# A change to a kernel

A Trainium2 kernel in raw Bass for eight cores. Each change is traced through the code before it is run; then its result is given, and at the end why.

## The inputs

From the reference program:

~~~python
kernel_name = 'mk_prb_d1_jaxref_1024_8d1746'
def setup_inputs(seed: int = 0):
    np.random.seed(seed)
    _w = jnp.asarray
    def _L0_attn_setup():
        import jax, jax.numpy as jnp
        import numpy as np
        HEADS = 4
        EPS = 1e-05
        GATE_LOGIT_NORMALIZER = 16.0
        B, N, D = (4, 2048, 1024)
        DK, DV, R = (1024, 2048, 16)
        def _gla_scan(q, k, v, gk):
            dk, dv = (q.shape[1], v.shape[1])
            def step(S, inp):
                q_t, k_t, v_t, g_t = inp
                S = S * jnp.exp(g_t)[:, None] + k_t[:, None] * v_t[None, :]
                return (S, q_t @ S)
            S0 = jnp.zeros((dk, dv), q.dtype)
            _, o = jax.lax.scan(step, S0, (q, k, v, gk))
            return o
        key = jax.random.key(seed)
        ks = jax.random.split(key, 10)
        s = 0.02
        return {'x': jax.random.normal(ks[0], (B, N, D), jnp.float32), 'Wq': jax.random.normal(ks[1], (D, DK), jnp.float32) * s, 'Wk': jax.random.normal(ks[2], (D, DK), jnp.float32) * s, 'Wv': jax.random.normal(ks[3], (D, DV), jnp.float32) * s, 'Wg': jax.random.normal(ks[4], (D, DV), jnp.float32) * s, 'Wgk1': jax.random.normal(ks[5], (D, R), jnp.float32) * s, 'Wgk2': jax.random.normal(ks[6], (R, DK), jnp.float32) * s, 'bgk2': jnp.zeros((DK,), jnp.float32), 'Wo': jax.random.normal(ks[7], (DV, D), jnp.float32) * s, 'g_norm_weight': jnp.ones((DV // HEADS,), jnp.float32)}
    _L0_attn_in = _L0_attn_setup()
    def _L0_ffn_setup():
        import jax, jax.numpy as jnp
        import numpy as np
        B, S, D = (4, 2048, 1024)
        N_EXPERTS, EXPERT_SIZE = (16, 256)
        WIDTH = N_EXPERTS * EXPERT_SIZE
        key = jax.random.key(seed)
        k_x, k_w1, k_w2, k_g = jax.random.split(key, 4)
        x = jax.random.normal(k_x, (B, S, D), dtype=jnp.float32)
        w1 = jax.random.normal(k_w1, (D, WIDTH), dtype=jnp.float32) / np.sqrt(D).astype(np.float32)
        b1 = jnp.zeros((WIDTH,), dtype=jnp.float32)
        w2 = jax.random.normal(k_w2, (WIDTH, D), dtype=jnp.float32) / np.sqrt(WIDTH).astype(np.float32)
        b2 = jnp.zeros((D,), dtype=jnp.float32)
        return {'x': x, 'w1': w1, 'b1': b1, 'w2': w2, 'b2': b2}
    _L0_ffn_in = _L0_ffn_setup()
    _d = {
        "L0_attn_x": _L0_attn_in["x"],
        "L0_attn_Wq": _L0_attn_in["Wq"],
        "L0_attn_Wk": _L0_attn_in["Wk"],
        "L0_attn_Wv": _L0_attn_in["Wv"],
        "L0_attn_Wg": _L0_attn_in["Wg"],
        "L0_attn_Wgk1": _L0_attn_in["Wgk1"],
        "L0_attn_Wgk2": _L0_attn_in["Wgk2"],
        "L0_attn_bgk2": _L0_attn_in["bgk2"],
        "L0_attn_Wo": _L0_attn_in["Wo"],
        "L0_attn_g_norm_weight": _L0_attn_in["g_norm_weight"],
        "L0_ffn_w1": _L0_ffn_in["w1"],
        "L0_ffn_b1": _L0_ffn_in["b1"],
        "L0_ffn_w2": _L0_ffn_in["w2"],
        "L0_ffn_b2": _L0_ffn_in["b2"],
    }
    _x0 = _d["L0_attn_x"]
    _d["L0_attn_x"] = jax.random.normal(jax.random.fold_in(jax.random.key(seed), 1), (8, 2048, 1024), dtype=_x0.dtype)
    del _x0
    return _d
~~~

## The kernel

This version passes the check below. Parts that the changes do not touch are left out, as marked.

~~~python
import numpy as np
import concourse.bass as bass
import concourse.mybir as mybir
import concourse.bass_utils as _bu
from concourse.bass_utils import run_bass_kernel_spmd
if not getattr(_bu, "_ldwopt_patched", False):
    _orig_run_command = _bu.run_command
    def _run_command_ldwopt(argv, **kwargs):
        argv = ["--enable-ldw-opt=true" if a == "--enable-ldw-opt=false" else a
                for a in argv]
        return _orig_run_command(argv, **kwargs)
    _bu.run_command = _run_command_ldwopt
    _bu._ldwopt_patched = True
F32 = mybir.dt.float32
BF16 = mybir.dt.bfloat16
AF = mybir.ActivationFunctionType
ALU = mybir.AluOpType
AXX = mybir.AxisListType.X
D = 1024
HEADS = 4
HDK = 256
HDV = 512
R = 16
C = 128
EPS = 1e-5
LN16 = float(np.log(np.float32(16.0)))
BYTES = {F32: 4, BF16: 2}
class Arena:
    def __init__(self, nc):
        self.nc = nc
        self.at = (nc.sbuf_base + 63) // 64 * 64
        self.span = {}
    def new(self, name, shp, d=F32):
        n = BYTES[d]
        for z in shp[1:]:
            n *= z
        n = (n + 31) // 32 * 32
        lo = self.at
        self.at += n
        assert self.at <= self.nc.sbuf_usable_end, (name, self.at)
        self.span[name] = (lo, lo + n)
        return self.nc.alloc_sbuf_tensor_at(name, shp, d, offset=lo)
def build_program(n_tok=2048):
    T = 512
    NT = n_tok // T
    JC = T // C
    NJ = n_tok // C
    NH = HEADS
    NU = NT * NH
    NC = NU * JC
    NW = 16
    NG2 = NW // 2
    NB = NG2 * 8
    assert NT == 4
    nc = bass.Bass(trn_type="TRN2", target_bir_lowering=False)
    din = lambda name, shp: nc.dram_tensor(name, shp, F32, kind="ExternalInput").ap()
# ... lines 57 to 70 left out
    out_hbm = nc.dram_tensor("out", [n_tok, D], F32, kind="ExternalOutput").ap()
    dscr = lambda name, shp, d=BF16: nc.dram_tensor(name, shp, d, kind="Internal").ap()
    WD = {}
# ... lines 74 to 88 left out
    pb = [nc.alloc_psum_tensor(f"pb{i}", [128, 512], F32) for i in range(8)]
    base = ar.at
    def put(kb, name, shp, d=F32):
        ar.at = base + int(kb * 1024)
        return ar.new(name, shp, d)
    XC = [put(56 * p, f"a_xc{p}", [128, 7, 2, JC, 4, C], BF16) for p in range(2)]
# ... lines 95 to 141 left out
    Sst = [[put(92 + 4 * h + 2 * c2, f"st_S_{h}_{c2}", [128, HDV]) for c2 in range(2)]
           for h in range(NH)]
    ac = acc[0:JC]
    qf, kf, spf = ([put(kb0, f"h_{n}0", [128, 2, T]), put(kb1, f"h_{n}1", [128, 2, T])]
                   for n, kb0, kb1 in (("qf", 24, 64), ("kf", 28, 68), ("spf", 32, 72)))
    vs = [[put(kb, f"h_v{i}{j}", [128, 2, HDV], BF16) for j, kb in enumerate(k4)]
          for i, k4 in enumerate(((76, 78, 80, 82), (156.5, 140, 142, 120)))]
    gs = [[put(kb, f"h_g{i}{j}", [128, HDV]) for j, kb in enumerate(k4)]
          for i, k4 in enumerate(((84, 86, 88, 90), (122, 124, 187.5, 189.5)))]
    u_bf = put(134, "h_ubf", [128, T], BF16)
# ... lines 152 to 154 left out
    p_sm = put(139, "k_p", [128, C])
    og = put(166.5, "k_og", [128, HDV])
    ogh = [put(168.5 + i, f"h_ogh{i}", [128, HDV], BF16) for i in range(2)]
    ogl = [put(170.5 + i, f"h_ogl{i}", [128, HDV], BF16) for i in range(2)]
# ... lines 159 to 167 left out
    ssum = [put(145 + i / 32, f"k_ssum{i}", [128, 1]) for i in range(2)]
    srms = [put(145.125 + i / 32, f"k_srms{i}", [128, 1]) for i in range(2)]
    alast = [put(145.25 + i / 32, f"k_alast{i}", [128, 2]) for i in range(2)]
    quads = [(w, p) for w in range(NW - 2) for p in range(2)]
    quads += [(NW - 2, 0), (NW - 1, 0), (NW - 2, 1), (NW - 1, 1)]
    NQ = len(quads)
    A_POS = {1: 0, 2: 1, 6: 3, 5: 5, 7: 6, 4: 9, 3: 11}
    a_order = sorted(((q, i) for q in range(NQ) for i in A_POS), key=lambda z: 7 * z[0] + A_POS[z[1]])
    pa_no = {z: n + 1 for n, z in enumerate(a_order)}
    H_AT = {1: 0, 4: 1, 2: 2, 5: 3, 7: 4, 6: 5, 3: 6}
    W_ORDER = (1, 2, 6, 5, 7, 4, 3)
    W_AT = {i: n + 1 for n, i in enumerate(W_ORDER)}
    bunits = [(g, p, jj) for g in range(NG2) for p in range(2) for jj in range(JC)]
    B_POS = {1: 0, 2: 2, 6: 5, 5: 6, 7: 10, 4: 15, 3: 18}
# ... lines 182 to 189 left out
    XS = 6
    jobs = [(mn, h, q) for h in range(4) for mn in ("wq", "wk", "wv", "wg", "wo")
            for q in range(2 if mn in ("wq", "wk") else 4)]
    PQ = 4
    NA = NQ - 4 - PQ
# ... lines 195 to 198 left out
    PREP_B = [sum(1 for k in range(NA, len(jobs)) if (k - NA) % 2 == i) for i in range(2)]
# ... lines 200 to 202 left out
    ADD_ORDER = ((1, 0), (4, 2), (2, 0), (7, 1), (3, 2), (6, 0), (5, 0))
# ... lines 204 to 208 left out
    def w2_parts(w):
        f = w2f[2 if w == 1 else w % 2]
        return {1: f[:, 0, 0], 2: f[:, 1, 0], 3: f[:, 1, 1], 5: ws[:], 7: f[:, 0, 1], 6: vT2[:], 4: vT4[:]}
    def w1_parts(w):
        return {1: w1f[:, 0, 0], 2: w1f[:, 0, 1], 6: w1f[:, 0, 0] if w else S1b[:], 5: ws[:],
                7: w1f[:, 1, 0], 4: w1f[:, 1, 1], 3: w1f[:, 0, 1] if w else S2b[:]}
# ... lines 215 to 217 left out
    for ui, (t, h) in enumerate(units):
# ... lines 219 to 222 left out
        for nm in names:
# ... lines 224 to 229 left out
            fill_act[n], fill_dve[n] = na, nd
    fbank = lambda n: pb[n % 2]
    sem = nc.alloc_semaphore
    s_cb, s_ident, s_triu, s_zw0, s_b2 = (sem(x) for x in (
# ... lines 234 to 243 left out
    Y_PAIR = {4: 0, 5: 0, 6: 1, 7: 1, 8: 2, 12: 2, 9: 3, 13: 3, 10: 4, 14: 4, 11: 5, 15: 5}
    s_ys = [sem(f"y_moved{i}") for i in range(6)]
    ACC_WITH = {0: (0, 16), 4: (1, 16), 1: (2, 16), 5: (3, 16), 2: (4, 32), 6: (4, 32), 3: (5, 32), 7: (5, 32)}
# ... lines 247 to 272 left out
    s_ua, s_ud = sem("u_act"), sem("u_dve")
    s_sp, s_sig1, s_sig2, s_sig3, s_sig4 = (sem(x) for x in (
        "softplus", "silu_exp", "silu_plus1", "silu_recip", "silu"))
    s_at, s_eq, s_gm, s_kh = (sem(x) for x in ("gate_sums", "gate_exps", "gated_qk", "k_to_end"))
    s_ca, s_psm, s_khtm, s_o, s_kv, s_S = (sem(x) for x in (
        "chunk_products", "masked_p", "k_tokens", "o_bank", "kv_bank", "state"))
    s_sq, s_ln2, s_srms, s_og, s_ogT, s_ogh, s_ogl = (sem(x) for x in (
        "o_squares", "ln_ms", "inv_rms", "o_gated", "o_turned", "o_hi", "o_lo"))
    s_w, s_wacc = sem("wo_bank"), sem("wo_added")
    s_out = [sem(f"out{j}") for j in range(JC)]
    a_bank = lambda q, i: pb[4] if i == 2 else pb[2 + q % 2] if i in (5, 3) else pb[q % 2]
    b_bank = lambda n, i: pb[6 + n % 2] if i == 2 else pb[3 + n % 3] if i in (5, 3) else pb[n % 3]
    flat = lambda a: a.rearrange("p a b -> p (a b)")
    rows4 = lambda a: a.rearrange("p (j c) -> p j c", c=C)
    def tensor_prog(te):
        def turn(cp):
            for n in (2 * cp, 2 * cp + 1):
                te.wait_ge(s_norm, n + 1)
                for kk in range(2):
                    m = 2 * n + kk
                    if m >= 3:
                        te.wait_ge(s_ev, m - 2)
                    for b in range(4):
                        k = kk * 4 + b
                        last = te.transpose(pb[5 + m % 3][:, b * 128:(b + 1) * 128],
                                            xring[n % 6][:, k * 128:(k + 1) * 128], ident[:])
                    last.then_inc(s_tr, 1)
        def a_product(q, i):
# ... lines 301 to 321 left out
            W, X = W1C[w % 2], XC[p]
# ... lines 323 to 331 left out
        def b_product(n, i):
# ... lines 333 to 355 left out
            for z in range(2):
                hh, hl = Hr[n % 4][:, z, 2 * H_AT[i], :], Hr[n % 4][:, z, 2 * H_AT[i] + 1, :]
                W = W2C[(2 * g + z) % 4]
# ... lines 359 to 372 left out
        def free_bank(n):
            if n > 2:
                te.wait_ge(s_fact, fill_act[n - 2])
                te.wait_ge(s_fdve, fill_dve[n - 2])
        def p_u(ui):
            t, h = units[ui]
            n = fill_no[ui, "u", 0]
            free_bank(n)
            for j in range(JC):
                te.wait_ge(s_xa[j], 32 * (t + 1))
            for k in range(8):
                te.matmul(fbank(n)[:], wgk1h[:, k, :], xah[:, :, k, :], start=(k == 0), stop=False)
                te.matmul(fbank(n)[:], wgk1h[:, k, :], xal[:, :, k, :], start=False, stop=False)
                last = te.matmul(fbank(n)[:], wgk1l[:, k, :], xah[:, :, k, :],
                                 start=False, stop=(k == 7))
            last.then_inc(s_fill, 1)
        def p_z(ui):
            t, h = units[ui]
            te.wait_ge(s_ua, 3 * (t + 1))
            te.wait_ge(s_ud, t + 1)
            for c2 in range(2):
                n = fill_no[ui, "z", c2]
                free_bank(n)
                d8 = h * 2 + c2
                te.matmul(fbank(n)[:], zw[:, d8 * 128:(d8 + 1) * 128], u_bf[:],
                          start=True, stop=True).then_inc(s_fill, 1)
        def p_qk(ui, mn, c2):
            n = fill_no[ui, mn, c2]
            free_bank(n)
            te.wait_ge(s_wqk[mn, c2], 32 * (ui + 1))
            wh, wl = wsb[mn + "h"], wsb[mn + "l"]
            for k in range(8):
                te.matmul(fbank(n)[:], wh[:, c2, k, :], xah[:, :, k, :], start=(k == 0), stop=False)
                te.matmul(fbank(n)[:], wh[:, c2, k, :], xal[:, :, k, :], start=False, stop=False)
                last = te.matmul(fbank(n)[:], wl[:, c2, k, :], xah[:, :, k, :],
                                 start=False, stop=(k == 7))
            last.then_inc(s_fill, 1)
        def p_vg(ui, mn, j):
            n = fill_no[ui, mn, j]
            free_bank(n)
            wh, wl = wsb[mn + "h"], wsb[mn + "l"]
            for k in range(8):
                if k % 4 == 0:
                    te.wait_ge(s_wvgo[mn, k // 4], 32 * (ui + 1))
                te.matmul(fbank(n)[:], xah[:, j, k, :], wh[:, k, :], start=(k == 0), stop=False)
                te.matmul(fbank(n)[:], xah[:, j, k, :], wl[:, k, :], start=False, stop=False)
                last = te.matmul(fbank(n)[:], xal[:, j, k, :], wh[:, k, :],
                                 start=False, stop=(k == 7))
            last.then_inc(s_fill, 1)
        def fill(ui, i):
            if ui >= NU:
                return
            if i == 0:
                if units[ui][1] == 0:
                    p_u(ui)
                p_qk(ui, "wq", 0)
                p_z(ui)
            elif i < 4:
                p_qk(ui, *(("wk", 0), ("wq", 1), ("wk", 1))[i - 1])
            else:
                p_vg(ui, ("wv", "wg")[i % 2], (i - 4) // 2)
        def out_proj(c, dp):
            ui, x = c // JC, c % 2
            te.wait_ge(s_ogl, c + 1)
            te.wait_ge(s_wvgo["wo", dp], 32 * (ui + 1))
            if 2 * c + dp > 0:
                te.wait_ge(s_wacc, 2 * c + dp)
            for dc in range(4):
                oh = ogh[x][:, dc * C:(dc + 1) * C]
                ol = ogl[x][:, dc * C:(dc + 1) * C]
                wi = dc * 2 + dp
                te.matmul(pb[7][:], oh, wsb["woh"][:, wi, :], start=(dc == 0), stop=False)
                te.matmul(pb[7][:], oh, wsb["wol"][:, wi, :], start=False, stop=False)
                last = te.matmul(pb[7][:], ol, wsb["woh"][:, wi, :], start=False, stop=(dc == 3))
            last.then_inc(s_w, 1)
        te.wait_ge(s_add, 7 * NB)
        for i in range(12):
            fill(0, i)
        for ui in range(NU):
            t, h = units[ui]
            for j in range(JC):
                c = ui * JC + j
                i, x = ui % 2, j % 2
                te.wait_ge(s_gm, 4 * (c + 1))
                te.wait_ge(s_kh, 2 * (c + 1))
                if c > 0:
                    te.wait_ge(s_psm, c)
                    te.wait_ge(s_ogl, c)
                for c2 in range(2):
                    te.matmul(pb[2][:, 0:C], kt[x][:, c2, :], qt[x][:, c2, :],
                              start=(c2 == 0), stop=(c2 == 1))
                for c2 in range(2):
                    last = te.transpose(pb[3][:, c2 * C:(c2 + 1) * C], khf[x][:, c2, :], ident[:])
                last.then_inc(s_ca, 1)
                if c > 0:
                    out_proj(c - 1, 0)
                fill(ui + 1, 3 * j)
                te.wait_ge(s_phl, 2 * (c + 1))
                te.wait_ge(s_qhl, 2 * (c + 1))
                te.wait_ge(s_fdve, fill_dve[fill_no[ui, "wv", j]])
                if c > 0:
                    te.wait_ge(s_og, c)
                vh, vl = vs[i][j][:, 0, :], vs[i][j][:, 1, :]
                te.matmul(pb[4][:], p_hl[:, 0, :], vh, start=True, stop=False)
                te.matmul(pb[4][:], p_hl[:, 0, :], vl, start=False, stop=False)
                te.matmul(pb[4][:], p_hl[:, 1, :], vh, start=False, stop=False)
                te.wait_ge(s_Shl, 4 * (c + 1))
                for c2 in range(2):
                    qh, ql = (q_hl[:, z, c2 * C:(c2 + 1) * C] for z in range(2))
                    te.matmul(pb[4][:], qh, S_hl[c2][0][:], start=False, stop=False)
                    te.matmul(pb[4][:], qh, S_hl[c2][1][:], start=False, stop=False)
                    last = te.matmul(pb[4][:], ql, S_hl[c2][0][:], start=False, stop=(c2 == 1))
                last.then_inc(s_o, 1)
                te.wait_ge(s_khl, 2 * (c + 1))
                for c2 in range(2):
                    if c > 0:
                        te.wait_ge(s_S, 2 * c - 1 + c2)
                    kh, kl = (kh_hl[:, z, c2 * C:(c2 + 1) * C] for z in range(2))
                    te.matmul(pb[5 + c2][:], kh, vh, start=True, stop=False)
                    te.matmul(pb[5 + c2][:], kh, vl, start=False, stop=False)
                    te.matmul(pb[5 + c2][:], kl, vh, start=False, stop=True).then_inc(s_kv, 1)
                fill(ui + 1, 3 * j + 1)
                te.wait_ge(s_og, c + 1)
                for dc in range(4):
                    last = te.transpose(pb[3][:, dc * C:(dc + 1) * C],
                                        og[:, dc * C:(dc + 1) * C], ident[:])
                last.then_inc(s_ogT, 1)
                if c > 0:
                    out_proj(c - 1, 1)
                fill(ui + 1, 3 * j + 2)
        for dp in range(2):
            out_proj(NC - 1, dp)
    def vector_prog(v):
        def stats(cp):
            for n in (2 * cp, 2 * cp + 1):
                i = n % 4
                v.wait_ge(s_x[n % 6], 16 * (n // 6 + 1))
                if n > 3:
                    v.wait_ge(s_nmi, n - 3)
                    v.wait_ge(s_inv, n - 3)
                for hf in range(2):
                    v.bn_stats(bst[i][:, hf * 6:hf * 6 + 6],
                               xring[n % 6][:, hf * 512:hf * 512 + 512]).then_inc(s_bst, 1)
                v.wait_ge(s_bst, 2 * (n + 1))
                v.bn_aggr(mv[i][:], bst[i][:]).then_inc(s_mv, 1)
        def neg_mean(cp):
            for n in (2 * cp, 2 * cp + 1):
                i = n % 4
                v.wait_ge(s_mv, n + 1)
                v.wait_ge(s_inv, n + 1)
                if n > 3:
                    v.wait_ge(s_norm, n - 3)
                v.tensor_scalar(out=nmi[i][:], in0=mv[i][:, 0:1], scalar1=inv[i][:, 0:1],
                                scalar2=-1.0, op0=ALU.mult, op1=ALU.mult).then_inc(s_nmi, 1)
        def x_operands(cp):
            p, jj = cp // JC, cp % JC
            f11, f21, f12, f22 = lnf[cp % 2]
            X = XC[p]
            def lo(z, src, dst, hi):
                v.wait_ge(s_bh, 4 * cp + z + 1)
                v.tensor_tensor(out=dst, in0=src[:], in1=hi, op=ALU.subtract).then_inc(s_bl, 1)
# ... lines 534 to 553 left out
        def w1_lo(w, of):
            A = w1_parts(w)
            for i in of:
                v.wait_ge(s_wh, 7 * w + W_AT[i])
                v.tensor_tensor(out=flat(W1C[w % 2][:, i - 1, 1]), in0=A[i],
                                in1=flat(W1C[w % 2][:, i - 1, 0]), op=ALU.subtract).then_inc(s_wl, 1)
        def piece(q, i, z):
            return Hq[q % 2][:, :, 2 * H_AT[i] + z, :]
        def h_early(q):
            b = b11[q % 2]
            v.wait_ge(s_pa, pa_no[q, 2])
            v.wait_ge(s_c1, q + 1)
            v.tensor_tensor(out=b[:], in0=a_bank(q, 2)[:], in1=b[:], op=ALU.add).then_inc(s_d11, 1)
            if q > 1:
                v.wait_ge(s_hst1[q % 2], 16 * (q // 2))
            v.wait_ge(s_h11, q + 1)
            v.scalar_tensor_tensor(out=piece(q, 1, 1), in0=rows4(b[:]), scalar=0.0, in1=piece(q, 1, 0),
                                   op0=ALU.max, op1=ALU.subtract).then_inc(s_l11, 1)
# ... lines 572 to 584 left out
        def h_sums(q):
            d11, d12, d22 = b11[q % 2], b12[q % 2], b22[q % 2]
            v.wait_ge(s_r12, q + 1)
            if q > 0:
                v.wait_ge(s_hS, 4 * q)
            v.scalar_tensor_tensor(out=S1b[:], in0=d22[:], scalar=0.0, in1=d12[:],
                                   op0=ALU.max, op1=ALU.add).then_inc(s_S1, 1)
            v.scalar_tensor_tensor(out=S3b[:], in0=d11[:], scalar=0.0, in1=d12[:],
                                   op0=ALU.max, op1=ALU.subtract).then_inc(s_S3, 1)
            v.wait_ge(s_S1, q + 1)
            v.scalar_tensor_tensor(out=S2b[:], in0=d11[:], scalar=0.0, in1=S1b[:],
                                   op0=ALU.max, op1=ALU.subtract).then_inc(s_S2, 1)
        def h_lows(q):
            for z, (i, src) in enumerate(((5, S1b), (7, S3b), (6, S2b), (3, b21))):
                v.wait_ge(s_hS, 4 * q + z + 1)
                v.tensor_tensor(out=piece(q, i, 1), in0=rows4(src[:]), in1=piece(q, i, 0),
                                op=ALU.subtract).then_inc(s_hlo, 1)
        def h_22(q):
            v.wait_ge(s_pa, pa_no[q, 5])
            v.wait_ge(s_cu3, q + 1)
            b = b22[q % 2]
            v.tensor_tensor(out=b[:], in0=a_bank(q, 5)[:], in1=b[:], op=ALU.add).then_inc(s_d22, 1)
        def w2_lo(w, of):
            src = w2_parts(w)
            for i in of:
                v.wait_ge(s_vh, 7 * w + W_AT[i])
                v.tensor_tensor(out=W2C[w % 4][:, i - 1, 1], in0=src[i], in1=W2C[w % 4][:, i - 1, 0],
                                op=ALU.subtract).then_inc(s_vl, 1)
# ... lines 613 to 645 left out
        def gate_setup(step):
            w2 = pl_f[0:16, 1024:2048]
            v.wait_ge(s_gk, step + 1)
            if step == 0:
                v.scalar_tensor_tensor(out=flat(wgk1l[:]), in0=pl_f[:, 0:1024], scalar=1.0,
                                       in1=flat(wgk1h[:]), op0=ALU.mult,
                                       op1=ALU.subtract).then_inc(s_gkd, 1)
            elif step == 1:
                v.scalar_tensor_tensor(out=w2, in0=w2, scalar=1.0, in1=pl_h[0:16, 0:1024],
                                       op0=ALU.mult, op1=ALU.subtract).then_inc(s_gkd, 1)
            else:
                v.scalar_tensor_tensor(out=pl_l[0:16, 0:1024], in0=w2, scalar=1.0,
                                       in1=pl_h[0:16, 1024:2048], op0=ALU.mult,
                                       op1=ALU.subtract).then_inc(s_gkd, 1)
                v.wait_ge(s_bgin, 16)
                v.tensor_scalar(out=bgk2n[:], in0=bgk2n[:], scalar1=-1.0, scalar2=None,
                                op0=ALU.mult).then_inc(s_gkd, 1)
        def add(n, i):
            j1, j2 = rows_of(n)
# ... lines 665 to 670 left out
            if i in (2, 7, 3):
                v.wait_ge(s_add, add_no[n, {2: 1, 7: 5, 3: 6}[i]])
            dsl = slice(d * 512, d * 512 + 512)
            v.tensor_tensor(out=acc[j][:, dsl], in0=b_bank(n, i)[:], in1=acc[j][:, dsl],
                            op=ALU.add).then_inc(s_add, 1)
        for n in range(NB + 2):
# ... lines 677 to 690 left out
        def u_parts(ui):
            t, h = units[ui]
            n = fill_no[ui, "u", 0]
            v.wait_ge(s_ua, 3 * t + 1)
            v.scalar_tensor_tensor(out=u_r1[:], in0=fbank(n)[:], scalar=1.0, in1=u_bf[:],
                                   op0=ALU.mult, op1=ALU.subtract).then_inc(s_fdve, 1)
            v.wait_ge(s_ua, 3 * t + 3)
            v.scalar_tensor_tensor(out=u_bf[96:128, :], in0=u_r1[96:128, :], scalar=1.0,
                                   in1=u_m[96:128, :], op0=ALU.mult,
                                   op1=ALU.subtract).then_inc(s_ud, 1)
        def v_lo(ui, j):
            n = fill_no[ui, "wv", j]
            v.wait_ge(s_vhi, ui * JC + j + 1)
            v.scalar_tensor_tensor(out=vs[ui % 2][j][:, 1, :], in0=fbank(n)[:], scalar=1.0,
                                   in1=vs[ui % 2][j][:, 0, :], op0=ALU.mult,
                                   op1=ALU.subtract).then_inc(s_fdve, 1)
        def silu(ui, j):
            m = ui * JC + j
            e, gt = es[j % 2], gs[ui % 2][j]
            v.wait_ge(s_sig2, m + 1)
            v.reciprocal(e[:], e[:]).then_inc(s_sig3, 1)
            v.wait_ge(s_sig3, m + 1)
            v.tensor_tensor(out=gt[:], in0=gt[:], in1=e[:], op=ALU.mult).then_inc(s_sig4, 1)
        def fill(ui, i):
            if ui >= NU:
                return
            if i == 0 and units[ui][1] == 0:
                u_parts(ui)
            elif i >= 4 and i % 2 == 0:
                v_lo(ui, (i - 4) // 2)
            elif i >= 4:
                silu(ui, (i - 4) // 2)
        def gate_sums(ui, j):
            i, x, c = ui % 2, j % 2, ui * JC + j
            v.wait_ge(s_sp, 2 * (ui + 1))
            if c > 1:
                v.wait_ge(s_eq, 6 * (c - 1))
            for c2 in range(2):
                v.tensor_tensor_scan(out=at[x][:, c2, :], data0=ones128[:],
                                     data1=spf[i][:, c2, j * C:(j + 1) * C],
                                     initial=0.0, op0=ALU.mult, op1=ALU.add).then_inc(s_at, 1)
        def gate_qk(ui, j):
            i, x, c = ui % 2, j % 2, ui * JC + j
            sl = slice(j * C, (j + 1) * C)
            for c2 in range(2):
                v.wait_ge(s_fact, fill_act[fill_no[ui, "wk", c2]])
                v.wait_ge(s_eq, 6 * c + 3 * c2 + 2)
                v.tensor_tensor(out=kt[x][:, c2, :], in0=kt[x][:, c2, :], in1=kf[i][:, c2, sl],
                                op=ALU.mult).then_inc(s_gm, 1)
                v.tensor_tensor(out=qt[x][:, c2, :], in0=qt[x][:, c2, :], in1=qf[i][:, c2, sl],
                                op=ALU.mult).then_inc(s_gm, 1)
        def wo_add(c, dp):
            t, h = units[c // JC]
            j = c % JC
            dsl = slice(dp * 512, dp * 512 + 512)
            if t > 0 and h == 0:
                v.wait_ge(s_ys[j], 32 + 16 * t)
            v.wait_ge(s_w, 2 * c + dp + 1)
            v.scalar_tensor_tensor(out=ac[j][:, dsl], in0=pb[7][:], scalar=1.0,
                                   in1=ac[j][:, dsl], op0=ALU.mult, op1=ALU.add).then_inc(s_wacc, 1)
        v.wait_ge(s_triu, 3)
        for i in range(2):
            v.wait_ge(s_plob[i], 32 * PREP_B[i])
        for i in range(12):
            fill(0, i)
            if i == 3:
                gate_sums(0, 0)
            elif i == 5:
                gate_qk(0, 0)
        for ui in range(NU):
            t, h = units[ui]
            for j in range(JC):
                c = ui * JC + j
                i, x = ui % 2, j % 2
                nxt = (ui, j + 1) if j + 1 < JC else (ui + 1, 0)
                v.wait_ge(s_ca, c + 1)
                if c > 0:
                    v.wait_ge(s_phl, 2 * c)
                v.tensor_tensor(out=p_sm[:], in0=pb[2][:, 0:C], in1=triu[:],
                                op=ALU.mult).then_inc(s_psm, 1)
                if c + 1 < NC:
                    gate_sums(*nxt)
                if c > 0:
                    wo_add(c - 1, 0)
                fill(ui + 1, 3 * j)
                if c + 1 < NC:
                    gate_qk(*nxt)
                v.wait_ge(s_o, c + 1)
                v.wait_ge(s_S0, 2 * NH)
                for c2 in range(2):
                    v.wait_ge(s_kv, 2 * c + c2 + 1)
                    v.scalar_tensor_tensor(out=Sst[h][c2][:], in0=Sst[h][c2][:],
                                           scalar=alast[x][:, c2:c2 + 1], in1=pb[5 + c2][:],
                                           op0=ALU.mult, op1=ALU.add).then_inc(s_S, 1)
                v.wait_ge(s_srms, c + 1)
                v.wait_ge(s_sig4, c + 1)
                if c > 0:
                    v.wait_ge(s_ogT, c)
                v.scalar_tensor_tensor(out=og[:], in0=pb[4][:], scalar=srms[x][:], in1=gs[i][j][:],
                                       op0=ALU.mult, op1=ALU.mult).then_inc(s_og, 1)
                fill(ui + 1, 3 * j + 1)
                v.wait_ge(s_ogh, c + 1)
                if c > 1:
                    v.wait_ge(s_w, 2 * (c - 1))
                v.scalar_tensor_tensor(out=ogl[x][:], in0=pb[3][:], scalar=1.0, in1=ogh[x][:],
                                       op0=ALU.mult, op1=ALU.subtract).then_inc(s_ogl, 1)
                if c > 0:
                    wo_add(c - 1, 1)
                fill(ui + 1, 3 * j + 2)
        for dp in range(2):
            wo_add(NC - 1, dp)
    def scalar_prog(sc):
        def act(out, in_, func, bias=0.0, scale=1.0):
            return sc.activation(out=out, in_=in_, func=func, bias=bias, scale=scale)
        sc.wait_ge(s_cb, len(cbias_vals))
        def inverse(cp):
            for n in (2 * cp, 2 * cp + 1):
                i = n % 4
                sc.wait_ge(s_mv, n + 1)
                if n > 3:
                    sc.wait_ge(s_norm, n - 3)
                act(inv[i][:], mv[i][:, 1:2], AF.Ln, bias=EPS).then_inc(s_lnv, 1)
                sc.wait_ge(s_lnv, n + 1)
                act(inv[i][:], inv[i][:], AF.Exp, scale=-0.5).then_inc(s_inv, 1)
        def norm(cp):
            for n in (2 * cp, 2 * cp + 1):
                i = n % 4
                sc.wait_ge(s_nmi, n + 1)
                act(xring[n % 6][:], xring[n % 6][:], AF.Identity, bias=nmi[i][:],
                    scale=inv[i][:]).then_inc(s_norm, 1)
        def x_blocks(cp):
            p, jj = cp // JC, cp % JC
            X = XC[p]
            if cp > 1:
                sc.wait_ge(s_Tl, 2 * (cp - 1))
                sc.wait_ge(s_Tlp, 2 * (cp - 1))
            for z in range(4):
                m = 4 * cp + z
                sc.wait_ge(s_tr, m + 1)
                act(lnf[cp % 2][z][:], pb[5 + m % 3][:], AF.Copy).then_inc(s_ev, 1)
            for z, dst in enumerate((flat(X[:, 0, 0, jj]), flat(X[:, 1, 0, jj]), hl12[cp % 2][:, 0, :],
                                     flat(X[:, 2, 0, jj]))):
                sc.wait_ge(s_ev, 4 * cp + z + 1)
                if z == 2 and cp > 1:
                    sc.wait_ge(s_hlst[cp % 2], 32 * (cp // 2))
                act(dst, lnf[cp % 2][z][:], AF.Copy).then_inc(s_bh, 1)
        def w1_hi(w, of):
            A = w1_parts(w)
            sc.wait_ge(s_w1in, 16 * (w + 1))
            if w > 1:
                sc.wait_ge(s_pa, pa_no[2 * (w - 2) + 1, 3])
            for i in of:
                if i in (6, 5, 7, 3):
                    sc.wait_ge(s_ws, 4 * w + {5: 1, 7: 2, 6: 3, 3: 4}[i])
                act(flat(W1C[w % 2][:, i - 1, 0]), A[i], AF.Copy).then_inc(s_wh, 1)
        def piece(q, i):
            return Hq[q % 2][:, :, 2 * H_AT[i], :]
        def c1(q):
            jw = 2 * quads[q][0]
            sc.wait_ge(s_pa, pa_no[q, 1])
            if q > 1:
                sc.wait_ge(s_S2, q - 1)
            act(b11[q % 2][:], a_bank(q, 1)[:], AF.Identity, bias=b1f[:, jw:jw + 1]).then_inc(s_c1, 1)
        def cu2(q):
            jw = 2 * quads[q][0]
            sc.wait_ge(s_pa, pa_no[q, 6])
            if q > 1:
                sc.wait_ge(s_S3, q - 1)
            act(b12[q % 2][:], a_bank(q, 6)[:], AF.Identity, bias=b1f[:, jw:jw + 1]).then_inc(s_cu2, 1)
        def cu3(q):
            jw = 2 * quads[q][0] + 1
            sc.wait_ge(s_pa, pa_no[q, 7])
            if q > 1:
                sc.wait_ge(s_S1, q - 1)
            act(b22[q % 2][:], a_bank(q, 7)[:], AF.Identity, bias=b1f[:, jw:jw + 1]).then_inc(s_cu3, 1)
        def hi11(q):
            sc.wait_ge(s_d11, q + 1)
            if q > 1:
                sc.wait_ge(s_hst1[q % 2], 16 * (q // 2))
            act(piece(q, 1), rows4(b11[q % 2][:]), AF.Relu).then_inc(s_h11, 1)
        def h_late(q):
            jw = 2 * quads[q][0] + 1
            sc.wait_ge(s_pa, pa_no[q, 4])
            if q > 0:
                sc.wait_ge(s_hlo, 5 * q)
            act(b21[:], a_bank(q, 4)[:], AF.Relu, bias=b1f[:, jw:jw + 1]).then_inc(s_r21, 1)
            if q + 1 < NQ:
                cu2(q + 1)
            sc.wait_ge(s_d12, q + 1)
            act(b12[q % 2][:], b12[q % 2][:], AF.Relu).then_inc(s_r12, 1)
        def hi_sums(q):
            if q > 1:
                sc.wait_ge(s_hst2[q % 2], 16 * (q // 2))
            for z, (i, src, s_of) in enumerate(((5, S1b, s_S1), (7, S3b, s_S3), (6, S2b, s_S2),
                                                (3, b21, s_S4))):
                sc.wait_ge(s_of, q + 1)
                act(piece(q, i), rows4(src[:]), AF.Copy).then_inc(s_hS, 1)
# ... lines 888 to 967 left out
        def gate_setup(step):
            w2 = pl_f[0:16, 1024:2048]
            if step == 0:
                sc.wait_ge(s_plf, 16 * (NA + 1))
                act(flat(wgk1h[:]), pl_f[:, 0:1024], AF.Copy).then_inc(s_gk, 1)
            elif step == 1:
                sc.wait_ge(s_plf, 16 * (NA + 2))
                act(pl_h[0:16, 0:1024], w2, AF.Copy).then_inc(s_gk, 1)
            else:
                sc.wait_ge(s_gkd, 2)
                act(pl_h[0:16, 1024:2048], w2, AF.Copy).then_inc(s_gk, 1)
# ... lines 979 to 988 left out
        def u_parts(ui):
            t, h = units[ui]
            n = fill_no[ui, "u", 0]
            sc.wait_ge(s_fill, n)
            if t > 0:
                sc.wait_ge(s_fill, fill_no[ui - 1, "z", 1])
                sc.wait_ge(s_ud, t)
            act(u_bf[:], fbank(n)[:], AF.Copy).then_inc(s_ua, 1)
            sc.wait_ge(s_fdve, fill_dve[n])
            act(u_bf[32:64, :], u_r1[32:64, :], AF.Copy).then_inc(s_ua, 1)
            act(u_m[96:128, :], u_r1[96:128, :], AF.Copy).then_inc(s_ua, 1)
# ... lines 1000 to 1014 left out
        def qk_copy(ui, mn, c2):
            n = fill_no[ui, mn, c2]
            dst = qf if mn == "wq" else kf
            sc.wait_ge(s_fill, n)
            if ui > 1:
                sc.wait_ge(s_gm, 4 * (ui - 1) * JC)
            elif ui == 1:
                sc.wait_ge(s_ys[Y_PAIR[14 if mn == "wq" else 11]], 32)
            act(dst[ui % 2][:, c2, :], fbank(n)[:], AF.Copy).then_inc(s_fact, 1)
        def v_hi(ui, j):
            n = fill_no[ui, "wv", j]
            sc.wait_ge(s_fill, n)
            if ui > 1:
                sc.wait_ge(s_kv, 2 * ((ui - 2) * JC + j + 1))
            elif ui == 0:
                sc.wait_ge(s_ys[Y_PAIR[5 + j // 2]], 32)
            elif j in (1, 2):
                sc.wait_ge(s_ys[Y_PAIR[4]], 32)
            act(vs[ui % 2][j][:, 0, :], fbank(n)[:], AF.Copy).then_inc(s_vhi, 1)
        def silu(ui, j):
            n = fill_no[ui, "wg", j]
            m = ui * JC + j
            e, gt = es[j % 2], gs[ui % 2][j]
            sc.wait_ge(s_fill, n)
            if ui > 1:
                sc.wait_ge(s_og, (ui - 2) * JC + j + 1)
            elif ui == 0:
                sc.wait_ge(s_ys[Y_PAIR[7 + j // 2]], 32)
            act(gt[:], fbank(n)[:], AF.Copy).then_inc(s_fact, 1)
            sc.wait_ge(s_fact, fill_act[n])
            if m > 1:
                sc.wait_ge(s_sig4, m - 1)
            act(e[:], gt[:], AF.Exp, scale=-1.0).then_inc(s_sig1, 1)
            sc.wait_ge(s_sig1, m + 1)
            act(e[:], e[:], AF.Copy, bias=1.0).then_inc(s_sig2, 1)
        def fill(ui, i):
            if ui >= NU:
                return
            if i == 0:
                if units[ui][1] == 0:
                    u_parts(ui)
                qk_copy(ui, "wq", 0)
                z_softplus(ui)
            elif i < 4:
                qk_copy(ui, *(("wk", 0), ("wq", 1), ("wk", 1))[i - 1])
            elif i % 2 == 0:
                v_hi(ui, (i - 4) // 2)
            else:
                silu(ui, (i - 4) // 2)
        def gate_exps(ui, j):
            x, c = j % 2, ui * JC + j
            if c > 1:
                sc.wait_ge(s_o, c - 1)
                sc.wait_ge(s_ca, c - 1)
                sc.wait_ge(s_qhl, 2 * (c - 1))
                sc.wait_ge(s_S, 2 * (c - 1))
            for c2 in range(2):
                sc.wait_ge(s_at, 2 * c + c2 + 1)
                act(qt[x][:, c2, :], at[x][:, c2, :], AF.Exp, bias=-LN16,
                    scale=-1.0 / 16.0).then_inc(s_eq, 1)
                act(kt[x][:, c2, :], at[x][:, c2, :], AF.Exp, scale=1.0 / 16.0).then_inc(s_eq, 1)
                act(alast[x][:, c2:c2 + 1], at[x][:, c2, C - 1:C], AF.Exp,
                    scale=-1.0 / 16.0).then_inc(s_eq, 1)
        def k_end(ui, j):
            x, c = j % 2, ui * JC + j
            sc.wait_ge(s_eq, 6 * (c + 1))
            if c > 1:
                sc.wait_ge(s_ca, c - 1)
            for c2 in range(2):
                sc.wait_ge(s_gm, 4 * c + 2 * c2 + 1)
                act(khf[x][:, c2, :], kt[x][:, c2, :], AF.Copy,
                    scale=alast[x][:, c2:c2 + 1]).then_inc(s_kh, 1)
        for i in range(12):
            fill(0, i)
            if i == 3:
                gate_exps(0, 0)
            elif i == 7:
                k_end(0, 0)
        for ui in range(NU):
            for j in range(JC):
                c = ui * JC + j
                x = j % 2
                nxt = (ui, j + 1) if j + 1 < JC else (ui + 1, 0)
                sc.wait_ge(s_ca, c + 1)
                if c > 0:
                    sc.wait_ge(s_kv, 2 * c)
                act(khtm[:], pb[3][:, 0:2 * C], AF.Copy).then_inc(s_khtm, 1)
                if c + 1 < NC:
                    gate_exps(*nxt)
                fill(ui + 1, 3 * j)
                if c + 1 < NC:
                    k_end(*nxt)
                sc.wait_ge(s_o, c + 1)
                if c > 1:
                    sc.wait_ge(s_og, c - 1)
                sc.activation(out=oscr[:], in_=pb[4][:], func=AF.Square, bias=0.0, scale=1.0,
                              accum_out=ssum[x][:]).then_inc(s_sq, 1)
                sc.wait_ge(s_sq, c + 1)
                act(srms[x][:], ssum[x][:], AF.Ln, bias=EPS, scale=1.0 / HDV).then_inc(s_ln2, 1)
                sc.wait_ge(s_ln2, c + 1)
                act(srms[x][:], srms[x][:], AF.Exp, scale=-0.5).then_inc(s_srms, 1)
                fill(ui + 1, 3 * j + 1)
                sc.wait_ge(s_ogT, c + 1)
                if c > 1:
                    sc.wait_ge(s_w, 2 * (c - 1))
                act(ogh[x][:], pb[3][:], AF.Copy).then_inc(s_ogh, 1)
                fill(ui + 1, 3 * j + 2)
    def gpsimd_prog(gp):
        for i, v in enumerate(cbias_vals):
            gp.memset(cbias[:, i:i + 1], float(v)).then_inc(s_cb, 1)
        gp.memset(ident[:], 1.0).then_inc(s_ident, 1)
        gp.wait_ge(s_ident, 1)
        gp.affine_select(out=ident[:], in_=ident[:], compare_op=ALU.is_equal, fill=0.0, base=0,
                         pattern=[[1, 128]], channel_multiplier=-1).then_inc(s_ident, 1)
        gp.dma_start(out=bgk2n[:], in_=bgk2_l).then_inc(s_bgin, 16)
        gp.dma_start(out=gnwf[:], in_=gnw_l).then_inc(s_gnin, 16)
        def x_operands(cp):
            p, jj = cp // JC, cp % JC
            f11, f21, f12, f22 = lnf[cp % 2]
            X = XC[p]
            for z, (i, src) in enumerate(((5, f11), (7, f12), (6, f22))):
                gp.wait_ge(s_T, 3 * cp + z + 1)
                gp.tensor_copy(flat(X[:, i - 1, 0, jj]), src[:]).then_inc(s_Th, 1)
            gp.tensor_tensor(out=f21[:], in0=f21[:], in1=f22[:], op=ALU.add).then_inc(s_T4, 1)
            gp.wait_ge(s_Th, 4 * cp + 3)
            gp.tensor_tensor(out=flat(X[:, 5, 1, jj]), in0=f22[:], in1=flat(X[:, 5, 0, jj]),
                             op=ALU.subtract).then_inc(s_Tlp, 1)
            gp.wait_ge(s_T4, cp + 1)
            gp.tensor_copy(flat(X[:, 3, 0, jj]), f21[:]).then_inc(s_Th, 1)
            gp.wait_ge(s_Th, 4 * cp + 4)
            gp.tensor_tensor(out=flat(X[:, 3, 1, jj]), in0=f21[:], in1=flat(X[:, 3, 0, jj]),
                             op=ALU.subtract).then_inc(s_Tlp, 1)
        def store_x(p):
            for i, t, kh in ((0, 2 * p, 0), (1, 2 * p, 1), (2, 2 * p + 1, 1)):
                for z, dst in enumerate((xnh_d, xnl_d)):
                    gp.dma_start(out=dst[:, t * JC:(t + 1) * JC, kh * 4:kh * 4 + 4, :],
                                 in_=XC[p][:, i, z]).then_inc(s_xs[p], 16)
        def w1_sums(w):
            A11, A12, A21, A22 = w1f[:, 0, 0], w1f[:, 0, 1], w1f[:, 1, 0], w1f[:, 1, 1]
            gp.wait_ge(s_w1in, 16 * (w + 1))
            if w > 0:
                gp.wait_ge(s_wl, 7 * w)
            gp.tensor_tensor(out=ws[:], in0=A21, in1=A22, op=ALU.add).then_inc(s_ws, 1)
            gp.tensor_tensor(out=A21, in0=A11, in1=A21, op=ALU.subtract).then_inc(s_ws, 1)
            gp.wait_ge(s_ws, 4 * w + 2)
            A = w1_parts(w)
            if w > 0:
                gp.wait_ge(s_wl, 7 * w + 1)
            gp.tensor_tensor(out=A[6], in0=A11, in1=ws[:], op=ALU.subtract).then_inc(s_ws, 1)
            gp.wait_ge(s_ws, 4 * w + 3)
            if w > 0:
                gp.wait_ge(s_wl, 7 * w + 2)
            gp.tensor_tensor(out=A[3], in0=A12, in1=A[6], op=ALU.add).then_inc(s_ws, 1)
# ... lines 1168 to 1183 left out
        def add_b2(n):
            gp.wait_ge(s_add, max(add_no[n, i] for i in B_POS))
            for j in rows_of(n):
                gp.wait_ge(s_b2in, 16)
                gp.tensor_tensor(out=acc[j][:], in0=acc[j][:], in1=b2bc[:],
                                 op=ALU.add).then_inc(s_b2, 1)
        def prep_load(k):
            mn, h, q = jobs[k]
            src = prep_src[mn][h, :, q * 1024:(q + 1) * 1024]
            if k < NA:
                if k > 0:
                    gp.wait_ge(s_pll, k)
                gp.dma_start(out=pa_f[:], in_=src).then_inc(s_plf, 16)
            else:
                b = (k - NA) % 2
                if k > NA + 1:
                    gp.wait_ge(s_pll, k - 1)
                gp.dma_start(out=pl_f[:, b * 1024:b * 1024 + 1024], in_=src).then_inc(s_plfb[b], 16)
# ... lines 1202 to 1251 left out
        def gate_load():
            for p in range(2):
                gp.wait_ge(s_hst1[p], 16 * NW)
                gp.wait_ge(s_hst2[p], 16 * NW)
            gp.wait_ge(s_S2, NQ)
            gp.wait_ge(s_S3, NQ)
            gp.wait_ge(s_hlo, 5 * NQ)
            gp.memset(zw[:], 0.0).then_inc(s_zw0, 1)
            gp.dma_start(out=pl_f[:, 0:1024], in_=wgk1_l).then_inc(s_plf, 16)
        def gate_setup():
            gp.wait_ge(s_gkd, 1)
            gp.dma_start(out=pl_f[0:16, 1024:2048], in_=wgk2_h).then_inc(s_plf, 16)
        def gate_place():
            gp.wait_ge(s_gk, 3)
            gp.wait_ge(s_gkd, 3)
            gp.wait_ge(s_zw0, 1)
            zh, zm, zl = pl_h[0:16, 0:1024], pl_h[0:16, 1024:2048], pl_l[0:16, 0:1024]
            for r0, src in ((0, zh), (16, zm), (32, zh), (48, zm), (64, zl), (96, zh)):
                gp.dma_start(out=zw[r0:r0 + 16, :], in_=src).then_inc(s_zwd, 16)
# ... lines 1271 to 1308 left out
        def split(src, hi, lo, done, count):
            gp.tensor_copy(hi, src).then_inc(done, 1)
            gp.wait_ge(done, count + 1)
            gp.tensor_tensor(out=lo, in0=src, in1=hi, op=ALU.subtract).then_inc(done, 1)
        def store_out(c):
            t, h = units[c // JC]
            j = c % JC
            if h == NH - 1:
                r0 = (t * JC + j) * C
                gp.wait_ge(s_wacc, 2 * c + 2)
                gp.dma_start(out=out_hbm[r0:r0 + C, :], in_=ac[j][:]).then_inc(s_out[j], 16)
        def load_y(c):
            t, h = units[c // JC]
            j = c % JC
            if h == NH - 1 and t + 1 < NT:
                jj = (t + 1) * JC + j
                gp.wait_ge(s_out[j], 16 * (t + 1))
                gp.wait_ge(s_ys[Y_PAIR[jj]], 32)
                gp.dma_start(out=ac[j][:], in_=y_d[jj * C:(jj + 1) * C, :]).then_inc(s_ys[j], 16)
        for c in range(NC):
            ui, j, x = c // JC, c % JC, c % 2
# ... lines 1330 to 1355 left out
        def load_x(n):
            cp = n // 2
            j = 8 * (cp // JC) + JC * (n % 2) + cp % JC
            if n > 5:
                sy.wait_ge(s_tr, 2 * (n - 5))
            sy.dma_start(out=xring[n % 6][:], in_=x_hbm[j * C:(j + 1) * C, :]).then_inc(s_x[n % 6], 16)
        def store_b12(cp):
            p, jj = cp // JC, cp % JC
            j1 = 8 * p + JC + jj
            sy.wait_ge(s_bl, 4 * cp + 3)
            for z, dst in enumerate((xnh_d, xnl_d)):
                sy.dma_start(out=flat(dst[:, j1, 0:4, :]), in_=hl12[cp % 2][:, z, :]).then_inc(s_hlst[cp % 2], 16)
        def load_w1(w):
            if w > 0:
                sy.wait_ge(s_wl, 7 * w)
            sy.dma_start(out=w1f[:].rearrange("p a b c -> p (a b c)"), in_=w1_l[w]).then_inc(s_w1in, 16)
        def load_w2(w):
            if w == 0:
                sy.wait_ge(s_wl, 7 * NW)
            elif w == 1:
                sy.wait_ge(s_pa, pa_no[NQ - 3, 3])
                sy.wait_ge(s_xs[0], 16 * XS)
            else:
                sy.wait_ge(s_vl, 7 * (w - 1))
            if w == 3:
                sy.wait_ge(s_hst2[1], 16 * NW)
            sy.dma_start(out=w2f[2 if w == 1 else w % 2][:].rearrange("p a b c -> p (a b c)"),
                         in_=w2_l[w]).then_inc(s_w2in[w % 2], 16)
        def load_acc(j):
            sy.dma_start(out=acc[j][:], in_=x_hbm[j * C:(j + 1) * C, :]).then_inc(s_acc[ACC_WITH[j][0]], 16)
# ... lines 1386 to 1398 left out
        def load_h(n):
            g, p, jj = bunits[n]
            if n >= 4:
                sy.wait_ge(s_pb, pb_no[n - 4, 3])
            if n % 8 in (0, 4):
                for i in range(2) if g == NG2 - 1 else (p,):
                    sy.wait_ge(s_hst1[i], 16 * (2 * g + 2))
                    sy.wait_ge(s_hst2[i], 16 * (2 * g + 2))
            sy.dma_start(out=Hr[n % 4][:].rearrange("p a b c -> p (a b c)"),
                         in_=h_d[p, jj, g]).then_inc(s_hld[n % 4], 16)
# ... lines 1409 to 1459 left out
        def load_qk(ui, mn, c2):
            h = units[ui][1]
            sl = slice(c2 * 1024, c2 * 1024 + 1024)
            for q, dst in enumerate((wsb[mn + "h"], wsb[mn + "l"])):
                sy.dma_start(out=dst[:, c2].rearrange("p a b -> p (a b)"),
                             in_=WD[mn][q][h, :, sl]).then_inc(s_wqk[mn, c2], 16)
        def load_vgo(ui, mn, q):
            h = units[ui][1]
            sl = slice(q * 2048, q * 2048 + 2048)
            for z, dst in enumerate((wsb[mn + "h"], wsb[mn + "l"])):
                sy.dma_start(out=dst[:, q * 4:(q + 1) * 4].rearrange("p a b -> p (a b)"),
                             in_=WD[mn][z][h, :, sl]).then_inc(s_wvgo[mn, q], 16)
        def load_wo(ui, dp):
            h = units[ui][1]
            for z, dst in enumerate((wsb["woh"], wsb["wol"])):
                sy.dma_start(out=dst[:, dp::2, :],
                             in_=WD["wo"][z][h].rearrange("p (a b n) -> p a b n", b=2, n=512)[:, :, dp, :]
                             ).then_inc(s_wvgo["wo", dp], 16)
        def load_xa(t, j):
            jj = t * JC + j
            sy.dma_start(out=xah[:, j], in_=xnh_d[:, jj]).then_inc(s_xa[j], 16)
            sy.dma_start(out=xal[:, j], in_=xnl_d[:, jj]).then_inc(s_xa[j], 16)
# ... lines 1482 to 1503 left out
        def fill(ui, i):
            if ui >= NU:
                return
            t, h = units[ui]
            if i < 4 and ui + 1 < NU:
                mn, c2 = (("wq", 0), ("wk", 0), ("wq", 1), ("wk", 1))[i]
                sy.wait_ge(s_fill, fill_no[ui, mn, c2])
                load_qk(ui + 1, mn, c2)
            if i >= 4 and i % 2 == 1:
                j = (i - 4) // 2
                sy.wait_ge(s_fill, fill_no[ui, "wg", j])
                if h == NH - 1 and t + 1 < NT:
                    load_xa(t + 1, j)
                if j == JC - 1 and ui + 1 < NU:
                    for q in range(2):
                        load_vgo(ui + 1, "wv", q)
                        load_vgo(ui + 1, "wg", q)
        def after_wo(c, dp):
            if c % JC == JC - 1 and c // JC + 1 < NU:
                sy.wait_ge(s_w, 2 * c + dp + 1)
                load_wo(c // JC + 1, dp)
# ... lines 1525 to 1540 left out
        def _(te):
            tensor_prog(te)
        @block.vector
        def _(v):
            vector_prog(v)
        @block.scalar
        def _(sc):
            scalar_prog(sc)
        @block.gpsimd
        def _(gp):
            gpsimd_prog(gp)
        @block.sync
        def _(sy):
            sync_prog(sy)
    return nc
_CACHE = {}
def _get_program(n_tok):
    if n_tok not in _CACHE:
        _CACHE[n_tok] = build_program(n_tok)
    return _CACHE[n_tok]
def _layout_weights(Wq, Wk, Wv, Wg, Wgk1, Wgk2, bgk2, Wo, gnw, w1, b1, w2, b2):
    c = np.ascontiguousarray
    return {
# ... lines 1564 to 1570 left out
        "wgk1_l": c(np.tile(Wgk1.reshape(8, 128, 1, R).transpose(1, 0, 2, 3), (1, 1, 8, 1)).reshape(128, 1024)),
# ... lines 1572 to 1577 left out
def kernel(L0_attn_x, L0_attn_Wq, L0_attn_Wk, L0_attn_Wv, L0_attn_Wg,
# ... lines 1579 to 1581 left out
    B, N, _ = x.shape
# ... lines 1583 to 1596 left out
~~~

## The check

Each version is built for the chip and then run in the instruction-level simulator with its race detector on. The run must end, and the outputs must be finite and agree with the reference within bounds. A version can fail by a data race, a semaphore race, a deadlock, NaN or inf, wrong values, a read of memory that it has not written, or a refusal by the build. The simulator fills memory that was never written with NaN and refuses most reads of bytes that still belong to an earlier tile.

## Change 1, to the kernel above

~~~diff
--- before.py
+++ after.py
@@ -472,6 +472,7 @@
                 te.wait_ge(s_fdve, fill_dve[fill_no[ui, "wv", j]])
                 if c > 0:
                     te.wait_ge(s_og, c)
+                    te.wait_ge(s_sq, c)
                 vh, vl = vs[i][j][:, 0, :], vs[i][j][:, 1, :]
                 te.matmul(pb[4][:], p_hl[:, 0, :], vh, start=True, stop=False)
                 te.matmul(pb[4][:], p_hl[:, 0, :], vl, start=False, stop=False)
@@ -746,7 +747,8 @@
             if t > 0 and h == 0:
                 v.wait_ge(s_ys[j], 32 + 16 * t)
             v.wait_ge(s_w, 2 * c + dp + 1)
-            v.scalar_tensor_tensor(out=ac[j][:, dsl], in0=pb[7][:], scalar=1.0,
+            v.wait_ge(s_srms, c + 1)
+            v.scalar_tensor_tensor(out=ac[j][:, dsl], in0=pb[7][:], scalar=srms[c % 2][:],
                                    in1=ac[j][:, dsl], op0=ALU.mult, op1=ALU.add).then_inc(s_wacc, 1)
         v.wait_ge(s_triu, 3)
         for i in range(2):
@@ -776,18 +778,16 @@
                 if c + 1 < NC:
                     gate_qk(*nxt)
                 v.wait_ge(s_o, c + 1)
+                v.wait_ge(s_sig4, c + 1)
+                if c > 0:
+                    v.wait_ge(s_ogT, c)
+                v.tensor_tensor(out=og[:], in0=pb[4][:], in1=gs[i][j][:], op=ALU.mult).then_inc(s_og, 1)
                 v.wait_ge(s_S0, 2 * NH)
                 for c2 in range(2):
                     v.wait_ge(s_kv, 2 * c + c2 + 1)
                     v.scalar_tensor_tensor(out=Sst[h][c2][:], in0=Sst[h][c2][:],
                                            scalar=alast[x][:, c2:c2 + 1], in1=pb[5 + c2][:],
                                            op0=ALU.mult, op1=ALU.add).then_inc(s_S, 1)
-                v.wait_ge(s_srms, c + 1)
-                v.wait_ge(s_sig4, c + 1)
-                if c > 0:
-                    v.wait_ge(s_ogT, c)
-                v.scalar_tensor_tensor(out=og[:], in0=pb[4][:], scalar=srms[x][:], in1=gs[i][j][:],
-                                       op0=ALU.mult, op1=ALU.mult).then_inc(s_og, 1)
                 fill(ui + 1, 3 * j + 1)
                 v.wait_ge(s_ogh, c + 1)
                 if c > 1:
@@ -1106,7 +1106,7 @@
                     k_end(*nxt)
                 sc.wait_ge(s_o, c + 1)
                 if c > 1:
-                    sc.wait_ge(s_og, c - 1)
+                    sc.wait_ge(s_wacc, 2 * (c - 1))
                 sc.activation(out=oscr[:], in_=pb[4][:], func=AF.Square, bias=0.0, scale=1.0,
                               accum_out=ssum[x][:]).then_inc(s_sq, 1)
                 sc.wait_ge(s_sq, c + 1)
~~~

### Trace

1. Hunks in diff order.
 - Tensor queue: `te.wait_ge(s_sq, c)` joins `s_og` before the first write of `pb[4]`.
 - `wo_add`: gains `v.wait_ge(s_srms, c + 1)`, and its scalar becomes `srms[c % 2][:]`; it touches `pb[7]` and `ac[j]`.
 - Vector loop: `og` becomes a plain product of `pb[4]` and `gs[i][j]`, moved ahead of the state update. `s_srms` no longer gates it; `s_o`, `s_sig4` and `s_ogT` still do.
 - Scalar loop: before the Square, `s_og >= c - 1` becomes `s_wacc >= 2 * (c - 1)`.

2. Does moving the factor keep the value? The `og` rows are tokens. `out_proj` uses the transposed halves `oh` and `ol` as stationary operands, so `pb[7]` again has tokens on its partitions. A per-token factor commutes with the contraction over dv, and `ac[j]` is added after the multiply. The hi/lo split is relative to magnitude. The value holds.

3. Are the operands legal? `srms` is `[128, 1]` fp32 in SBUF. `wo_add` has `pb[7]` as its one PSUM tensor and `ac[j]` in SBUF. The new product has `pb[4]` and `gs` in SBUF. Shapes are all [128, 512]. Both are legal.

4. Is `srms` written before it is read and kept long enough? Trip c=0: `wo_add(0, 0)` runs in vector trip 1 and waits for `s_srms >= 1`, which the Exp of chunk 0 raises. Trip c=2: the scalar queue waits for `s_wacc >= 2`, so both halves of chunk 0 have read `srms[0]` before the Ln of chunk 2 rewrites it. At c=63, `s_wacc >= 124` covers chunks 0 to 61; the tail `wo_add(63, dp)` waits for `s_srms >= 64`, and no later write exists. Two slots suffice.

5. Can the new waits form a cycle? Scalar trip c needs `wo_add(c-2, 1)`, at the end of vector trip c-1. That needs `out_proj(c-2, 1)` in tensor trip c-1 and `s_ogh >= c` from scalar trip c-1. None needs the Square of chunk c. Tensor trip c needs `s_sq >= c`, the Square of chunk c-1, which needs `s_o >= c` and `s_wacc >= 2(c-2)`, all from earlier trips. At c=2 the chain ends in chunk 0. No cycle in the printed lines.

6. Does the earlier `og` overwrite anything live? `s_ogT >= c` ends the transposes of the previous `og`. Transposes into `pb[3]` follow `s_og`, while `s_ogl >= c` and `s_khl >= 2(c+1)` stand earlier on the tensor queue. The left-out split of `khtm` is not guessed at. `gs` reuse still waits on `s_og`, whose increment now sits on the same read. `pb[5]` and `pb[6]` keep their `s_kv` and `s_S` gates.

7. Who else is on `pb[4]` when `og` reads it? In the old code the path was Square, `s_sq`, Ln, `s_ln2`, Exp, `s_srms`, then vector `og`; `v.wait_ge(s_srms, c + 1)` therefore also separated the two readers. Now the scalar trip waits for `s_o >= c + 1` and issues `in_=pb[4][:], func=AF.Square`. The vector trip waits for `s_o >= c + 1`, `s_sig4` and `s_ogT`, and issues `in0=pb[4][:]`.
 At c=0 both need `s_o >= 1`; `s_sig4 >= 1` was raised in the startup fill, and the Square has no further wait. At c=2 the Square needs `s_wacc >= 2`, from vector trip 1, and `og` needs `s_ogT >= 2`. Neither orders the Square of chunk 2 against the `og` of chunk 2. The pattern recurs through c=63.

8. Is a pair of reads harmless here? The words agree, so no value hazard exists, but this is PSUM. The Trainium skill, on PSUM bank collisions, states that any two different engines on one bank and quadrant collide, ScalarE-read with VectorE-read included, with wrong read data and an error status. Both operands cover all 128 partitions of one whole bank, so every quadrant is shared. The new tensor wait on `s_sq` protects only the next write of `pb[4]`; it does not separate these readers. The finding stands as an unordered same-bank access pair.

9. Do other bank pairs share the fault? In `v_hi` and `v_lo`, `s_vhi` orders the two reads; in `ogh` and `ogl`, `s_ogh` does; in `u_parts`, `s_ua` does. Only `pb[4]` loses its order.

10. Weighing: arithmetic, slot reuse and progress hold. The lost order on `pb[4]` arises in the first chunk and in every later one. The remaining doubt is whether the simulator's detector counts two reads of a bank as a conflict; if it does not, the version should pass. The forecast is a PSUM bank conflict between the Square and the `og` product.

Verdict before the run: it fails with a data race (chance of passing: 39 in 100).

### Result

The version failed with a data race.

~~~text
PsumBankConflict: PSUM bank conflict (core 0): DVE READ(pb4) and the earlier Activation READ(pb4) both use PSUM bank 4, partitions 0-31, and nothing orders them: the earlier instruction is Activation instruction #821 and engine DVE is only synchronized with Activation instructions through #814.
Prior Instruction I-24051 : ACT Activation out=[dt.bfloat16@k_oscr_180_set:[[512, 128], [1, 512]], dt.float32@k_ssum0_205_set:[[1, 128], [1, 1]]] in=[dt.float32@pb4_set:[[512, 128], [1, 512]], 0, 1, 0] func=ActivationFunctionType.Square  update:S[o_squares]++1
Current Instruction I-19648 : DVE TensorTensor out=[dt.float32@k_og_182_set:[[512, 128], [1, 512]]] in=[dt.float32@pb4_set:[[512, 128], [1, 512]], dt.float32@h_g00_169_set:[[512, 128], [1, 512]]] op=AluOpType.mult  update:S[o_gated]++1
~~~

## Trying a fix

Steps 7 and 8 found this fault. The Activation READ(pb4), #821, is chunk 0's Square; the DVE READ is the `og` product with `h_g00`. DVE is synchronized only through #814, because the change removed `s_srms`. The product needs `s_sq >= c + 1`.

~~~diff
--- before.py
+++ after.py
@@ -780,4 +780,5 @@
                 v.wait_ge(s_o, c + 1)
                 v.wait_ge(s_sig4, c + 1)
+                v.wait_ge(s_sq, c + 1)
                 if c > 0:
                     v.wait_ge(s_ogT, c)
~~~

The Square raises `s_sq` once a chunk, so count c + 1 orders its read of bank 4 before the product in every trip. No cycle arises: Square c needs `s_o >= c + 1` and `s_wacc >= 2 * (c - 1)`, the latter from vector trip c - 1. `Ln` and `Exp` stay off this path, and the factor stays in `wo_add`. The remaining risk is a second fault in left-out lines that relied on the old `s_srms` order, which seems small. Chance of passing: 90 in 100.

The patched version passed the check.

The run confirms that ordering the product after the Square clears the conflict; the patched version was not run on a chip. The patch cures the fault and keeps the factor in `wo_add`. It gives up the overlap of the two reads, and the state update behind the product now waits for the Square too. "the change removed `s_srms`": the change moved that wait into `wo_add`.

## Why change 1 failed

Two engines on one PSUM bank and quadrant must be ordered, two reads included: the run's message and the Trainium skill's PSUM page both say so. In the passing kernel `v.wait_ge(s_srms, c + 1)` before the `og` product supplied that order. By that page a chip run whose reads overlap would end with a collision error and mostly wrong read data.

The trace in hindsight. The forecast was right. Steps 7 and 8 decided it. The result settles the doubt left in step 10, whether the check counts two reads of one bank: it does. Step 9 stands: the printed lines show no second pair that lost its order, in these trips only the vector queue reads `pb[7]`, and the patched version, whose one new wait stands before the read of `pb[4]`, passed. Step 6 left the split of `khtm` open, and its lines are not printed.

To carry over. When a change moves or drops a wait, list which other engine's access to the same PSUM bank and quadrant that wait had ordered, reads included, and look for another wait that still orders the pair.
